# A change to a kernel

A Trainium2 kernel in raw Bass. Each change is traced through the code before it is run; then its result is given, and at the end why.

## The inputs

From the reference program:

~~~python
kernel_name = 'mk_pixart_seq_d4_seqx_r4_4a2764'
~~~

The reference program's inputs, by name, type and shape:

~~~text
x: float32 [2, 1024, 256]
cond_1024: float32 [2, 256]
ctx_1024: float32 [2, 77, 256]
mask_BxS2_bf1: bool [2, 77]
mask_SxS_bk0: bool [1024, 1024]
L0_xcond_adaLN_W: float32 [256, 2304]
L0_xcond_adaLN_b: float32 [2304]
L0_xcond_norm1_w: float32 [256]
L0_xcond_qkv_W: float32 [256, 768]
L0_xcond_attn_out_W: float32 [256, 256]
L0_xcond_normc_w: float32 [256]
L0_xcond_cq_W: float32 [256, 256]
L0_xcond_ck_W: float32 [256, 256]
L0_xcond_cv_W: float32 [256, 256]
L0_xcond_co_W: float32 [256, 256]
L0_xcond_norm2_w: float32 [256]
L0_xcond_mlp_W1: float32 [256, 1024]
L0_xcond_mlp_b1: float32 [1024]
L0_xcond_mlp_W2: float32 [1024, 256]
L0_xcond_mlp_b2: float32 [256]
L1_xcond_W_mod: float32 [256, 1536]
L1_xcond_b_mod: float32 [1536]
L1_xcond_W_qkv: float32 [256, 768]
L1_xcond_b_qkv: float32 [768]
L1_xcond_W_proj: float32 [256, 256]
L1_xcond_b_proj: float32 [256]
L1_xcond_W_qc: float32 [256, 256]
L1_xcond_b_qc: float32 [256]
L1_xcond_W_kvc: float32 [256, 512]
L1_xcond_b_kvc: float32 [512]
L1_xcond_W_cproj: float32 [256, 256]
L1_xcond_b_cproj: float32 [256]
L1_xcond_W_mlp1: float32 [256, 1024]
L1_xcond_b_mlp1: float32 [1024]
L1_xcond_W_mlp2: float32 [1024, 256]
L1_xcond_b_mlp2: float32 [256]
L2_xcond_w_ada: float32 [256, 2304]
L2_xcond_b_ada: float32 [2304]
L2_xcond_w_qkv: float32 [256, 768]
L2_xcond_b_qkv: float32 [768]
L2_xcond_w_so: float32 [256, 256]
L2_xcond_b_so: float32 [256]
L2_xcond_w_q: float32 [256, 256]
L2_xcond_b_q: float32 [256]
L2_xcond_w_kv: float32 [256, 512]
L2_xcond_b_kv: float32 [512]
L2_xcond_w_co: float32 [256, 256]
L2_xcond_b_co: float32 [256]
L2_xcond_w_m1: float32 [256, 2048]
L2_xcond_b_m1: float32 [2048]
L2_xcond_w_m2: float32 [1024, 256]
L2_xcond_b_m2: float32 [256]
L3_xcond_ln1_w: float32 [512, 256]
L3_xcond_ln1_b: float32 [512]
L3_xcond_ln2_w: float32 [512, 256]
L3_xcond_ln2_b: float32 [512]
L3_xcond_ln3_w: float32 [512, 256]
L3_xcond_ln3_b: float32 [512]
L3_xcond_qkv_w: float32 [768, 256]
L3_xcond_sa_out_w: float32 [256, 256]
L3_xcond_q_w: float32 [256, 256]
L3_xcond_k_w: float32 [256, 256]
L3_xcond_v_w: float32 [256, 256]
L3_xcond_ca_out_w: float32 [256, 256]
L3_xcond_ffn_w1: float32 [1024, 256]
L3_xcond_ffn_b1: float32 [1024]
L3_xcond_ffn_w2: float32 [256, 1024]
L3_xcond_ffn_b2: float32 [256]
~~~

## The kernel

This version passes the check below. Parts that the changes do not touch are left out, as marked.

~~~python
from contextlib import ExitStack
import numpy as np
import concourse.bass as bass
from concourse import mybir
BATCH, TOKENS, FEAT = 2, 1024, 256
HEADS, HEAD = 16, 16
CTX = 77
HIDDEN = 1024
TOPK = 16
WINDOW, SHIFT = 128, 64
P = 128
KF = FEAT // P
TILES = TOKENS // P
GROUP = 4
GROUPS = HEADS // GROUP
BLOCK = 512
BLOCKS = TOKENS // BLOCK
PARTS = 6 * HEAD
ROWS = PARTS + 3
PART_OF = {"q": (0, 0, 0, 1, 1, 2), "k": (0, 1, 2, 0, 1, 0)}
VCOLS = 2 * HEAD
A_SLOTS, B_SLOTS, RING = 2, 3, 3
LEAD = 10
NEG = -float(2.0 ** 100)
GONE = -3.0e38
LAYERS = [
    dict(name="L0", eps=1e-5, rope=512, cross_rope=0, mask=True, kind="full", silu_cond=False, act="tanh",
         mod=["adaLN_W"], gates=(2, 5, 8), norms=[(1, 0), (4, 3), (7, 6)]),
    dict(name="L1", eps=1e-6, rope=0, cross_rope=0, mask=False, kind="full", silu_cond=True, act="tanh",
         gates=(2, None, 5), norms=[(1, 0), None, (4, 3)]),
    dict(name="L2", eps=1e-6, rope=0, cross_rope=0, mask=False, kind="window", silu_cond=True, act="swiglu",
         gates=(2, 5, 8), norms=[(1, 0), (4, 3), (7, 6)]),
    dict(name="L3", eps=1e-5, rope=1024, cross_rope=1024, mask=False, kind="full", silu_cond=False, act="erf",
         gates=(None, None, None), norms=[(0, 1), (0, 1), (0, 1)]),
]
NORMS = [(l, i) for l, cfg in enumerate(LAYERS) for i in range(3) if cfg["norms"][i] is not None]
NCOLS = len(NORMS) * 2 * KF
class Step(dict):
    def __getattr__(self, name):
        return self[name]
    def __setattr__(self, name, value):
        self[name] = value
def plan():
    steps = []
    count = dict(m=0, a=1, b=0, c=0, split=0, pv=0, xn=0, xadd=0, group=0, q=0, k=0, od=0, gate=0,
                 ost=0, stats=0, topk=0, mid=0)
    all_groups = []
    turned_topk = []
# ... lines 49 to 52 left out
    def take(kind, n=1):
        count[kind] += n
        return count[kind] - n
    def add(kind, **kw):
        s = Step(kind=kind, **kw)
        steps.append(s)
        return s
    def norm_steps(l, i):
        last = []
        for b in range(BATCH):
            n = take("stats")
            add("stats", l=l, i=i, b=b, stats=n, xadd=count["xadd"])
            for blk in range(BLOCKS):
                s = add("norm", l=l, i=i, b=b, blk=blk, b0=take("b", KF), xn=take("xn"), stats=n)
                turned.append(s.b0 + KF)
                s.xn_b = turned[-3] if len(turned) > 2 else 0
            last.append(s.b0 + KF - 1)
        return last
    def project(l, which, b, hh, blk, ht, rope, whiches_cross):
        s = add("project", l=l, which=which, b=b, hh=hh, blk=blk, ht=ht, bn=take("b"), rope=rope,
                split=take("split"), width=BLOCK, cross=whiches_cross,
                before=projected[which] // BLOCKS)
        projected[which] += 1
        return s
    def rotate(s):
        if s.rope:
            s.an = take("a")
            add("rotate", of=s)
        add("split", of=s)
        if s.blk == BLOCKS - 1:
            buf = s.which
            take(buf)
            add("scratch", of=s)
    def attention(l, cross, ht):
        cfg = LAYERS[l]
        kind = "topk" if cross and cfg["kind"] == "window" else "cross" if cross else cfg["kind"]
        whiches = ("q",) if cross else ("q", "k")
        first, second = [], []
        groups = []
        for n in range(BATCH * GROUPS):
            g = Step(l=l, cross=cross, akind=kind, b=n // GROUPS, g=n % GROUPS, local=n, n=take("group"))
            g.m = take("m") if kind != "topk" else None
# ... lines 95 to 97 left out
        def projection_items(b, hh):
            return [("project", b, hh, w, blk) for w in whiches for blk in range(BLOCKS)]
        spread = {"full": {0: [(0, 1)], 1: [(1, 0)], 2: [(1, 1)]},
                  "window": {0: [(0, 1)], 1: [(1, 0)], 2: [(1, 1)]},
                  "cross": {0: [(0, 1), (1, 0)], 1: [(1, 1)]},
                  "topk": {0: [(0, 1)], 1: [(1, 0), (1, 1)]}}[kind]
        first += projection_items(0, 0) + [("flush",)]
        for g in groups:
            first.append(("load", g))
            units = {"full": GROUP * TILES, "window": GROUP, "cross": TILES // 2, "topk": 0}[kind]
# ... lines 108 to 116 left out
            if kind != "topk":
# ... lines 118 to 126 left out
        pos = 0
        emitted = {}
        unsplit = []
        def do_first():
            nonlocal pos
            item = first[pos]
            pos += 1
            if item[0] == "project":
                _, b, hh, which, blk = item
                s = project(l, which, b, hh, blk, ht[b], cfg["cross_rope" if cross else "rope"], cross)
                if unsplit:
                    rotate(unsplit.pop())
                unsplit.append(s)
                return 0
            if item[0] == "flush":
                rotate(unsplit.pop())
                return 0
            if item[0] == "load":
                g = item[1]
                g.written = {w: count[w] for w in whiches}
                g.before = all_groups[g.n - RING] if g.n >= RING else None
                filled[g.slot] += len(whiches)
                g.filled = filled[g.slot]
                add("load", g=g)
                return 0
            if item[0] == "first":
                _, g, u = item
                add("first", g=g, u=u, an=take("a"))
                g.last_a = count["a"] - 1
                return 1
            g = item[1]
            g.max_b = take("b")
            maxima[g.slot] += 1
            g.max_filled = maxima[g.slot]
            add("max", g=g, m=g.m)
            emitted[g.n] = True
            return 0
        def run_first(units, until=None):
            nonlocal pos
            done = 0
            while pos < len(first):
                if until is not None:
                    if until in emitted:
                        return
                elif done >= units:
                    if first[pos][0] not in ("max", "project", "flush"):
                        return
                done += do_first()
        per_group = {"full": GROUP * TILES, "window": GROUP, "cross": TILES // 2, "topk": 0}[kind]
        total_steps = BLOCKS * (TILES if kind == "full" else 1)
        per_step = per_group // total_steps if per_group else 0
        lead = LEAD if kind == "full" else per_group
        if kind == "topk":
            while pos < len(first) and not (first[pos][0] == "load" and first[pos][1].local >= 2):
                do_first()
        else:
            run_first(0, until=groups[0].n)
            run_first(lead)
# ... lines 185 to 187 left out
        def tick():
            for item in list(late):
                item[0] -= 1
                if item[0] <= 0:
                    late.remove(item)
                    item[1]()
        def emit_pv():
            nonlocal pending
            if pending is None:
                return
            s = pending
            pending = None
            take("pv")
            if s.kt == 0:
                s.g.cn = take("c")
            s.cn = s.g.cn
            add("pv", of=s)
            if s.last:
                s.ost = take("ost")
                add("out_stage", of=s)
        def turn_topk():
            nonlocal pending
            if not unturned:
                return
            k = unturned.pop()
            k.bn = take("b", 2)
            k.ep_b = turned_topk[-1] if turned_topk else 0
            turned_topk.append(k.bn + 2)
            add("topk_turn", of=k)
            if k.t == TILES // BLOCKS // 2 - 1:
                k.of.last_b = count["b"] - 1
                pending = k.of
                emit_pv()
        unturned = []
        def out_of(g):
            s = add("dense", l=l, b=g.b, hh=g.g // 2, n=take("od"), ost=g.ost_last, akind=kind)
            late.append([1, lambda: add("reciprocal", of=s)])
            late.append([3 if kind == "full" else 2, lambda: add("normalise", of=s)])
            if g.g == GROUPS - 1:
                def out():
                    for u in range(TILES // 2):
                        add("out", l=l, cross=cross, b=g.b, u=u, an=take("a"), od=count["od"], xadd=take("xadd"),
                            gate=gates_seen)
                late.append([6 if kind == "full" else 3, out])
        for item in second:
            if item[0] == "v":
                g = item[1]
                emit_pv()
# ... lines 236 to 239 left out
            elif item[0] == "second":
                _, g, qh, kt, last = item
                if kind == "topk":
                    while pos < len(first) and not (first[pos][0] == "load" and first[pos][1].local > g.local + 1):
# ... lines 244 to 247 left out
                if kind == "topk":
                    for t in range(TILES // BLOCKS // 2):
                        k = add("topk", of=s, g=g, qh=qh, t=t, an=take("a"), n=take("topk"))
# ... lines 251 to 260 left out
                if kind != "topk":
                    pending = s
                tick()
            else:
                g = item[1]
                if kind == "topk":
                    turn_topk()
                emit_pv()
                g.ost_last = count["ost"] - 1
                g.pv_last = count["pv"] - 1
                if g.g % 2 == 1:
                    out_of(g)
# ... lines 273 to 275 left out
    for l, cfg in enumerate(LAYERS):
# ... lines 277 to 307 left out
        def down(h):
            for u in range(BLOCK // P // 2):
                add("down", l=l, b=h.b, blk=h.blk, u=u, an=take("a"), xadd=take("xadd"), par=h.par,
                    hid_b=h.hid_b, hid_a=h.hid_a, gate=gates_seen)
            if l == len(LAYERS) - 1:
                add("store", b=h.b, blk=h.blk, xadd=count["xadd"])
# ... lines 314 to 324 left out
def blocks_kernel(nc, ins, out):
    f32, bf16, u8 = mybir.dt.float32, mybir.dt.bfloat16, mybir.dt.uint8
    ALU, ACT, AX = mybir.AluOpType, mybir.ActivationFunctionType, mybir.AxisListType
    steps, total = plan()
    ctx = ExitStack()
    with ctx:
        def sb(name, shape, dt=f32):
            return ctx.enter_context(nc.sbuf_tensor(name, shape, dt))
        def sem(name):
            return ctx.enter_context(nc.semaphore(name))
        X = sb("x_tok", [P, BATCH * TILES, FEAT])
        HT = sb("h_feat", [P, KF, BATCH, TOKENS])
        RINGS = sb("rings", [P, 2, RING * GROUP * TOKENS // 2])
        Q6 = RINGS[:, 0, :].bitcast(bf16).rearrange("p (s h t) -> p s h t", s=RING, h=GROUP)
        K6 = RINGS[:, 1, :].bitcast(bf16).rearrange("p (s h t) -> p s h t", s=RING, h=GROUP)
        KC = RINGS[:, 1, :].bitcast(bf16).rearrange("p (s t) -> p s t", s=RING)[:, :, 0:HEADS * 80]\
            .rearrange("p s (h t) -> p s h t", t=80)
        WORK = sb("work", [P, 5120])
        RAW = WORK[:, 0:1024].rearrange("p (s t) -> p s t", s=2)
        ROT = WORK[:, 1024:1536]
        CTN = WORK[:, 1536:1536 + KF * BATCH * CTX].rearrange("p (k t) -> p k t", k=KF)
        SPLIT = {w: WORK[:, o:o + 1536].bitcast(bf16).rearrange("p (j t) -> p j t", j=3)
                 for w, o in (("q", 2048), ("k", 3584))}
        HID = [RINGS[:, 0, 0:4096].rearrange("p (j t) -> p j t", j=HIDDEN // P),
               WORK[:, 0:4096].rearrange("p (j t) -> p j t", j=HIDDEN // P)]
        VA = sb("v_and_ones", [P, TILES, HEADS, VCOLS])
        PT = sb("probs", [P, 2, GROUP, BLOCK])
        XN = PT[:, 0, :, :].rearrange("p (s c) t -> p s (c t)", s=2).rearrange("p s (c t) -> p s c t", t=FEAT)
        OST = sb("out_stage", [P, 2, BLOCK])
        DEN = sb("denominators", [P, TOKENS])
        GW = DEN[:, 0:KF * FEAT].rearrange("p (k f) -> p k f", k=KF)
        WR = sb("w_mlp", [P, 8192])
        MASKT = WR[:, 0:4096].bitcast(bf16).rearrange("p (t q) -> p t q", t=TILES)
        MASKQ = WR[:, 4096:8192].bitcast(bf16).rearrange("p (t q) -> p t q", t=TILES)
        W2 = WR[:, 4096:6144].rearrange("p (k f) -> p k f", k=HIDDEN // P)
        ROPE_L3 = WR[:, 6144:8192].rearrange("p (c t) -> p c t", c=2)
        NSC = 2 * GROUP * CTX
        TS = WR[:, 6144:6144 + 2 * NSC].rearrange("p (s i k) -> p s i k", s=2, k=CTX)
        EP = WR[:, 6144 + 2 * NSC:6144 + 3 * NSC].rearrange("p (i k) -> p i k", k=CTX)
        S3 = RINGS[:, 1, 4096:4096 + 2 * NSC].rearrange("p (s i k) -> p s i k", s=2, k=CTX)
        WQKV = sb("w_qkv", [P, KF, 3 * FEAT])
        WO = sb("w_out", [P, KF, FEAT])
        WCQ = sb("w_cross_q", [P, KF, FEAT])
        WCKV = sb("w_cross_kv", [P, KF, 2 * FEAT])
        MISC = sb("rope0_or_context", [P, 1024])
        ROPE_L0 = MISC[:, :].rearrange("p (c t) -> p c t", c=2)
        CTOK = MISC[0:CTX, 0:512].rearrange("p (b f) -> p b f", b=BATCH)
        CNRM = MISC[0:CTX, 512:1024].rearrange("p (b f) -> p b f", b=BATCH)
        GB = sb("gates", [P, BATCH, 2, FEAT])
        TMP = sb("branch_out", [P, 2, FEAT])
        BB = sb("row_biases", [P, 3, FEAT])
        CTXT = sb("ctx_feat", [P, KF, BATCH * CTX])
        IDF = sb("ident_f", [P, P])
        IDB = sb("ident_b", [P, P], bf16)
        ROTM = sb("rot_matrix", [P, P])
        COND = sb("cond", [P, 2, KF, BATCH])
        MODC = sb("mod_cols", [P, NCOLS, BATCH])
        MODB = sb("mod_bias_and_weight", [P, 2, NCOLS])
        COLS = sb("bias_cols", [P, 4, 24])
        STAT = sb("bn_stats", [P, TILES, 6])
        MV = sb("mean_var", [P, BATCH, TILES, 2])
        RSTD = sb("rstd", [P, BATCH, TILES])
        NM = sb("row_max", [P, 2, GROUP * TILES])
        NT = sb("neg_max", [GROUP * TILES, 2, P])
        MS = sb("neg_max_parts", [GROUP * TILES, 2, 3, P], bf16)
        JUNK = sb("masked_scores", [P, TOKENS], bf16)
        M8 = WORK[:, 1848:1976].rearrange("p (s i k) -> p s i k", s=2, k=8)
        M8B = WORK[:, 1976:2040].rearrange("p (i k) -> p i k", k=8)
        MROW = WORK[0:1, 1848:1848 + CTX].bitcast(bf16).rearrange("p (b t) -> p b t", b=BATCH)
        MCOL = sb("kv_mask_col", [CTX, BATCH])
        ONE = WORK[0:1, 1928:1928 + P // 2].bitcast(bf16)
        PA = ctx.enter_context(nc.psum_tensor("ring_a", [P, A_SLOTS, 1024], f32))
        PB = ctx.enter_context(nc.psum_tensor("ring_b", [P, B_SLOTS, BLOCK], f32))
        PC = ctx.enter_context(nc.psum_tensor("ring_c", [P, BLOCK], f32))
        QK_SCR = {w: nc.dram_tensor(f"scr_{w}", [BATCH, HEADS, 6, HEAD, TOKENS], bf16, kind="Internal").ap()
                  for w in "qk"}
        KC_SCR = nc.dram_tensor("scr_ctx_k", [HEADS, 6, HEAD, BATCH * CTX], bf16, kind="Internal").ap()
        MX_SCR = nc.dram_tensor("scr_max", [2, 3, GROUP * TILES, P], bf16, kind="Internal").ap()
        R_SCR = nc.dram_tensor("scr_recip", [2, 8, TOKENS], f32, kind="Internal").ap()
        O_SCR = nc.dram_tensor("scr_out", [BATCH, HEADS, VCOLS, TOKENS], f32, kind="Internal").ap()
        a_full, a_evac = sem("ring_a_filled"), sem("ring_a_evacuated")
        b_full, b_evac = sem("ring_b_filled"), sem("ring_b_evacuated")
        c_evac = sem("ring_c_evacuated")
# ... lines 408 to 410 left out
        k_ones, mask_ready = sem("k_ones_ready"), sem("mask_bias_ready")
# ... lines 412 to 422 left out
        od_in, norm_done, x_add = sem("dense_out_in"), sem("out_normalised"), sem("residual_added")
        tk_sel, tk_arg, tk_exp = sem("top_k_marked"), sem("top_k_arguments"), sem("top_k_exps")
# ... lines 425 to 427 left out
        def bcast(ap, n):
            return ap.unsqueeze(1).broadcast_to([ap.shape[0], n, ap.shape[-1]])
        def w1_view(l):
            n = 2 * HIDDEN if LAYERS[l]["act"] == "swiglu" else HIDDEN
            return WR[:, 0:KF * n].rearrange("p (k f) -> p k f", k=KF)
        def mod_col(l, i, s, kf):
            return (NORMS.index((l, i)) * 2 + s) * KF + kf
        rope_of = {0: ROPE_L0, 3: ROPE_L3}
        def rope_cols(s, c):
            t = rope_of[s.l][:, c, :]
            if s.which == "ck":
                return bcast(t[:, 0:CTX], BATCH)
            at = (s.blk * BLOCK) % s.rope
            return t[:, at:at + BLOCK]
        def tok_view(ap, s):
            return ap[:, 0:s.width].rearrange("p (b t) -> p b t", b=BATCH) if s.which == "ck" else ap[:, 0:s.width]
        def keys_of(g):
            return CTX if g.cross else P
        block = ctx.enter_context(nc.Block())
        @block.sync
        def _(sp):
            def weight(name, dst, src):
                sp.dma_start(dst, src).then_inc(w_in[name], 16)
            def kp(w):
                return w.rearrange("(k p) f -> p k f", p=P)
            def row(v):
                return v.rearrange("(o f) -> o f", o=1).broadcast_to([P, v.shape[0]])
# ... lines 455 to 461 left out
            MODW = RINGS[:, :, :].rearrange("p a t -> p (a t)")[:, 0:KF * NCOLS // KF * FEAT]\
# ... lines 463 to 573 left out
        def _(pe):
            def need_a(n):
                if n >= A_SLOTS:
                    pe.wait_ge(a_evac, n - A_SLOTS + 1)
                return PA[:, n % A_SLOTS, :]
            def need_b(n):
                if n >= B_SLOTS:
                    pe.wait_ge(b_evac, n - B_SLOTS + 1)
                return PB[:, n % B_SLOTS, :]
            mm = nc.tensor.matmul
            MODW = RINGS[:, :, :].rearrange("p a t -> p (a t)")[:, 0:KF * NCOLS // KF * FEAT]\
# ... lines 585 to 597 left out
            for s in steps:
# ... lines 599 to 665 left out
                elif s.kind in ("first", "topk"):
                    g = s.g
                    pe.wait_ge(ring_in[g.slot], 16 * g.filled)
                    if g.cross:
                        pe.wait_ge(kc_in, 32 * (g.l + 1))
# ... lines 671 to 676 left out
                    elif g.akind == "window":
                        for w in range(TILES):
                            last = mm(ps[:, w * P:(w + 1) * P], Q6[0:PARTS, g.slot, s.u, w * P:(w + 1) * P],
                                      K6[0:PARTS, g.slot, s.u, w * P:(w + 1) * P], start=True, stop=True)
                    else:
                        pair = s.u if s.kind == "first" else s.qh * 2 + s.t
# ... lines 683 to 694 left out
                elif s.kind == "max":
                    pe.wait_ge(a_evac, s.g.last_a + 1)
                    nc.tensor.transpose(need_b(s.g.max_b)[0:GROUP * TILES, 0:P], NM[:, s.m % 2, :], IDF[:])\
                        .then_inc(b_full, 1)
                elif s.kind == "scores":
                    s, h0, bn = s.of, s.h0, s.bn
                    g = s.g
                    pe.wait_ge(max_in[g.slot], 16 * g.max_filled)
                    pe.wait_ge(k_ones, 2 if g.l == 3 else 1)
                    if g.akind == "full" and LAYERS[g.l]["mask"]:
                        pe.wait_ge(mask_ready, 4)
                    q0 = s.qh * BLOCK
                    for h in (h0, h0 + 1):
                        ps = need_b(bn + h - h0)
                        if g.akind == "full":
                            masked = LAYERS[g.l]["mask"]
                            if masked:
                                mm(ps[:, :], IDB[:], MASKT[:, s.kt, q0:q0 + BLOCK], start=True, stop=False)
                            last = mm(ps[:, :], K6[0:ROWS, g.slot, h, s.kt * P:(s.kt + 1) * P],
                                      Q6[0:ROWS, g.slot, h, q0:q0 + BLOCK], start=not masked, stop=True)
                        elif g.akind == "window":
                            for i in range(BLOCK // WINDOW):
                                w = q0 + i * P
                                last = mm(ps[:, i * P:(i + 1) * P], K6[0:ROWS, g.slot, h, w:w + P],
                                          Q6[0:ROWS, g.slot, h, w:w + P], start=True, stop=True)
                        else:
                            last = mm(ps[0:CTX, :], KC[0:ROWS, g.b, g.g * GROUP + h, 0:CTX],
                                      Q6[0:ROWS, g.slot, h, q0:q0 + BLOCK], start=True, stop=True)
                        last.then_inc(b_full, 1)
                elif s.kind == "topk_turn":
                    k = s.of
                    pe.wait_ge(tk_exp, k.n + 1)
                    for t in range(2):
                        ps = need_b(k.bn + t)
                        for h in range(GROUP):
                            last = nc.tensor.transpose(ps[0:CTX, h * P:(h + 1) * P], EP[:, t * GROUP + h, :], IDF[:])
                        last.then_inc(b_full, 1)
                elif s.kind == "pv":
                    s = s.of
                    g, n = s.g, keys_of(s.g)
                    pe.wait_ge(b_evac, s.last_b + 1)
                    pe.wait_ge(a_evac, s.v_a + 1)
                    if s.kt == 0 and s.cn:
                        pe.wait_ge(c_evac, s.cn)
# ... lines 739 to 782 left out
        def _(act):
            def from_b(n):
                act.wait_ge(b_full, n + 1)
                return PB[:, n % B_SLOTS, :]
# ... lines 787 to 790 left out
            for s in steps:
# ... lines 792 to 827 left out
                elif s.kind == "max":
                    ps = from_b(s.g.max_b)
                    if s.m >= 2:
                        act.wait_ge(max_split, s.m - 1)
                    f(NT[:, s.m % 2, :], ps[0:GROUP * TILES, 0:P], ACT.Copy, scale=-1.0).then_inc(b_evac, 1)
                elif s.kind == "scores":
                    s, h0, bn = s.of, s.h0, s.bn
                    n = keys_of(s.g)
                    for h in (h0, h0 + 1):
                        ps = from_b(bn + h - h0)
                        if s.pv >= 2:
                            act.wait_ge(pv_done, s.pv - 1)
                        kw = dict(bias=MCOL[:, s.g.b:s.g.b + 1]) if s.g.cross and LAYERS[s.g.l]["mask"] else {}
                        f(PT[0:n, s.pv % 2, h, :], ps[0:n, :], ACT.Exp, **kw).then_inc(b_evac, 1)
                elif s.kind == "topk_turn":
                    k = s.of
                    act.wait_ge(tk_arg, k.n + 1)
                    f(EP, EP, ACT.Exp).then_inc(tk_exp, 1)
                    if k.of.pv >= 2:
                        act.wait_ge(pv_done, k.of.pv - 1)
                    for t in range(2):
                        ps = from_b(k.bn + t)
                        at = (k.t * 2 + t) * P
                        f(PT[0:CTX, k.of.pv % 2, :, at:at + P], ps[0:CTX, :].rearrange("p (h t) -> p h t", h=GROUP),
                          ACT.Copy).then_inc(b_evac, 1)
                elif s.kind == "out_stage":
                    s = s.of
                    act.wait_ge(pv_done, s.pv + 1)
                    if s.ost >= 2:
                        act.wait_ge(ost_out[s.ost % 2], 16 * (s.ost // 2))
                    f(OST[:, s.ost % 2, :], PC[:, :], ACT.Copy).then_inc(c_evac, 1)
                elif s.kind == "up":
                    ps = from_b(s.bn)
                    fn = {"tanh": ACT.Gelu_apprx_tanh, "erf": ACT.Gelu, "swiglu": ACT.Silu}[LAYERS[s.l]["act"]]
                    f(HID[s.par][:, s.j, :], ps, fn, bias=COLS[:, s.l, 8 + s.j:9 + s.j]).then_inc(b_evac, 1)
        @block.vector
        def _(dve):
            chain = [0]
            def link(ins_):
                chain[0] += 1
                ins_.then_inc(dve_step, 1)
                dve.wait_ge(dve_step, chain[0])
            def from_a(n):
                dve.wait_ge(a_full, n + 1)
                return PA[:, n % A_SLOTS, :]
            v = nc.vector
            def variance(var, eps):
                v.tensor_scalar(var, var, eps, None, ALU.add).then_inc(stats_ready, 1)
            def rstd(y, var, t, n):
                dve.wait_ge(rstd_ready, n + 1)
                link(v.reciprocal(y, y))
                link(v.tensor_tensor(t, y, y, ALU.mult))
                link(v.tensor_tensor(t, t, var, ALU.mult))
                link(v.tensor_scalar(t, t, -0.5, 1.5, ALU.mult, ALU.add))
                link(v.tensor_tensor(y, y, t, ALU.mult))
# ... lines 883 to 901 left out
            for s in steps:
# ... lines 903 to 967 left out
                elif s.kind in ("v", "ctx_v"):
# ... lines 969 to 975 left out
                    for t in range(nt):
                        bias = BB[0:n, 2, :].rearrange("p (h d) -> p h d", h=HEADS)
                        last = v.tensor_tensor(dst[:, t], src[:, t], bias, ALU.add)
                    last.then_inc(a_evac, 1)
                elif s.kind == "first":
                    g = s.g
                    ps = from_a(s.an)
                    if g.akind == "full" and LAYERS[g.l]["mask"]:
                        dve.wait_ge(mask_ready, 4)
                        h, t = s.u // TILES, s.u % TILES
                        dve.wait_ge(a_evac, s.an)
                        v.tensor_tensor_reduce(out=JUNK[:], in0=ps, in1=MASKQ[:, t, :], scale=1.0, scalar=-3.4e38,
                                               op0=ALU.add, op1=ALU.max, accum_out=NM[:, g.m % 2, s.u:s.u + 1])\
                            .then_inc(a_evac, 1)
                    elif g.akind == "full":
                        v.tensor_reduce(NM[:, g.m % 2, s.u:s.u + 1], ps, AX.X, ALU.max).then_inc(a_evac, 1)
                    elif g.akind == "window":
                        v.tensor_reduce(NM[:, g.m % 2, s.u * TILES:(s.u + 1) * TILES],
                                        ps.rearrange("p (w k) -> p w k", k=P), AX.X, ALU.max).then_inc(a_evac, 1)
                    else:
                        o = NM[:, g.m % 2, :].rearrange("p (h q) -> p q h", h=GROUP)
                        i_ = ps.rearrange("p (q h k) -> p q h k", q=2, k=P)
                        for t in range(2):
                            last = v.tensor_reduce(o[:, 2 * s.u + t, :], i_[:, t, 0:GROUP, 0:CTX], AX.X, ALU.max)
                        last.then_inc(a_evac, 1)
                elif s.kind == "topk":
                    p2 = s.n % 2
                    ps = from_a(s.an).rearrange("p (q h k) -> p q h k", q=2, k=P)
                    if s.n >= 2:
                        dve.wait_ge(tk_arg, s.n - 1)
                    for t in range(2):
                        last = v.tensor_copy(TS[:, p2, t * GROUP:(t + 1) * GROUP, :], ps[:, t, 0:GROUP, 0:CTX])
                    last.then_inc(a_evac, 1)
                    dve.wait_ge(a_evac, s.an + 1)
                    for i in range(8):
                        last = v.max(M8[:, p2, i, :], TS[:, p2, i, :])
# ... lines 1012 to 1018 left out
                    for i in range(8):
                        last = v.match_replace(S3[:, p2, i, :], M8B[:, i, :], S3[:, p2, i, :], GONE)
                    last.then_inc(tk_sel, 1)
                    dve.wait_ge(tk_sel, s.n + 1)
                elif s.kind == "reciprocal":
                    s = s.of
                    dve.wait_ge(den_in, 16 * (s.n + 1))
                    v.reciprocal(DEN[:, 0:TOKENS // HEAD], DEN[:, 0:TOKENS // HEAD]).then_inc(recip_done, 1)
                elif s.kind == "normalise":
                    s = s.of
                    dve.wait_ge(od_in, s.need)
                    v.tensor_tensor(HT[:, s.hh, s.b, :], HT[:, s.hh, s.b, :], DEN[:], ALU.mult).then_inc(norm_done, 1)
                elif s.kind in ("out", "down"):
# ... lines 1032 to 1046 left out
        def _(pool):
            chain = [0]
            def link(ins_):
                chain[0] += 1
                ins_.then_inc(pool_step, 1)
                pool.wait_ge(pool_step, chain[0])
# ... lines 1053 to 1055 left out
            for n, (dst, src) in enumerate(((MASKT, raw[:, 0:2048].bitcast(u8).rearrange("p (t q) -> p t q", t=TILES)),
# ... lines 1057 to 1059 left out
                (g_.tensor_scalar(dst, src, -1.0, -NEG, ALU.add, ALU.mult)
                 .then_inc(mask_ready, 1))
                pool.wait_ge(mask_ready, n + 1)
            pool.wait_ge(a_evac, 1)
            g_.memset(K6[PARTS:P, :, :, :], 1.0).then_inc(k_ones, 1)
            pool.wait_ge(k_ones, 1)
            for s in steps:
                if s.kind == "gate":
                    if s.l == 2 and s.i == 2:
                        g_.memset(K6[PARTS:P, 2, :, :], 1.0).then_inc(k_ones, 1)
                        pool.wait_ge(k_ones, 2)
                elif s.kind == "max":
                    p2 = s.m % 2
                    pool.wait_ge(b_evac, s.g.max_b + 1)
                    r, parts = NT[:, p2, :], MS[:, p2]
                    link(g_.tensor_copy(parts[:, 0, :], r))
                    link(g_.tensor_tensor(out=r, in0=r, in1=parts[:, 0, :], op=ALU.subtract))
                    link(g_.tensor_copy(parts[:, 1, :], r))
                    g_.tensor_tensor(out=parts[:, 2, :], in0=r, in1=parts[:, 1, :], op=ALU.subtract)\
                        .then_inc(max_split, 1)
                    pool.wait_ge(max_split, s.m + 1)
                    pool.dma_start(MX_SCR[p2].rearrange("j r t -> r j t"), MS[:, p2]).then_inc(mx_out, 16)
                    pool.wait_ge(mx_out, 16 * (s.m + 1))
                    pool.dma_start(Q6[PARTS:ROWS, s.g.slot].rearrange("p h t -> p (h t)"),
                                   MX_SCR[p2].rearrange("j r t -> j (r t)")).then_inc(max_in[s.g.slot], 16)
                elif s.kind == "topk":
                    p2 = s.n % 2
                    pool.wait_ge(tk_sel, s.n + 1)
                    link(g_.tensor_scalar(S3[:, p2], S3[:, p2], GONE * 0.9, -1.0e30, ALU.is_gt, ALU.mult))
                    if s.n:
                        pool.wait_ge(b_full, s.ep_b)
                    m = M8[:, p2, :, 0:1].broadcast_to([P, 8, CTX])
                    link(g_.tensor_tensor(out=EP, in0=TS[:, p2], in1=m, op=ALU.subtract))
                    g_.tensor_tensor(out=EP, in0=EP, in1=S3[:, p2], op=ALU.add).then_inc(tk_arg, 1)
                    pool.wait_ge(tk_arg, s.n + 1)
                elif s.kind in ("out", "down"):
                    i = 2 if s.kind == "down" else int(s.cross)
                    pool.wait_ge(a_evac, s.an + 1)
                    if LAYERS[s.l]["gates"][i] is not None:
                        pool.wait_ge(gate_ready, s.gate)
                        link(g_.tensor_tensor(out=TMP[:], in0=TMP[:], in1=bcast(GB[:, s.b, 1, :], 2), op=ALU.add))
                    t0 = s.b * TILES + (s.blk * 4 if s.kind == "down" else 0) + s.u * 2
                    g_.tensor_tensor(out=X[:, t0:t0 + 2, :], in0=X[:, t0:t0 + 2, :], in1=TMP[:], op=ALU.add)\
                        .then_inc(x_add, 1)
                    pool.wait_ge(x_add, s.xadd + 1)
def kernel(**inputs):
    import concourse.bacc as bacc
# ... lines 1107 to 1110 left out
    def cols(v):
        return v.reshape(-1, P).T
    def rope_table(n, repeat):
        inv = 1.0 / 10000.0 ** (np.arange(0, HEAD, 2, dtype=f32) / f32(HEAD))
        ang = np.outer(np.concatenate([inv, inv]), np.arange(n, dtype=f32)).astype(f32)
        sign = np.concatenate([-np.ones(HEAD // 2), np.ones(HEAD // 2)])[:, None]
        return np.stack([np.tile(np.cos(ang), (8, 1)), np.tile(np.sin(ang) * sign, (8, 1))], 1).astype(f32)
# ... lines 1118 to 1120 left out
    L = {l: (lambda n, l=l: a[f"L{l}_xcond_{n}"]) for l in range(4)}
# ... lines 1122 to 1180 left out
    for name, v in d.items():
        v = np.ascontiguousarray(v)
        arrays["in_" + name] = v
        aps[name] = nc.dram_tensor("in_" + name, v.shape, mybir.dt.from_np(v.dtype), kind="ExternalInput").ap()
    out = nc.dram_tensor("out_x", (BATCH, TOKENS, FEAT), mybir.dt.float32, kind="ExternalOutput").ap()
# ... lines 1186 to 1189 left out
~~~

## The check

Each version is built for the chip and then run in the instruction-level simulator with its race detector on. The run must end, and the outputs must be finite and agree with the reference within bounds. A version can fail by a data race, a semaphore race, a deadlock, NaN or inf, wrong values, a read of memory that it has not written, or a refusal by the build. The simulator fills memory that was never written with NaN and refuses most reads of bytes that still belong to an earlier tile. The race detector takes semaphore waits and drains, with what follows from them, as order. Queue order serves between TensorE's matmuls and transposes, except in the row-tile case below; on another engine it does not order a compute instruction's write after an earlier compute instruction's read, whatever the distance. It also counts as data races, when nothing orders them, two engines on one PSUM bank and 32-partition quadrant, reads included; two matmuls from different row tiles of one tiling mode into one bank and quadrant; and two Pool instructions in which different Q7 cores both read or both write the same 16 partitions, the cores being counted from each operand's start partition. A wait on an engine's compute instruction covers its earlier compute instructions. Most reads of SBUF or PSUM bytes last written under another tensor's name are refused, padding included.

## Change 1, to the kernel above

~~~diff
--- before.py
+++ after.py
@@ -43,7 +43,7 @@
 def plan():
     steps = []
     count = dict(m=0, a=1, b=0, c=0, split=0, pv=0, xn=0, xadd=0, group=0, q=0, k=0, od=0, gate=0,
-                 ost=0, stats=0, topk=0, mid=0)
+                 ost=0, stats=0, topk=0, mid=0, sel=0)
     all_groups = []
     turned_topk = []
     projected = dict(q=0, k=0)
@@ -85,26 +85,26 @@
             add("scratch", of=s)
     def attention(l, cross, ht):
         cfg = LAYERS[l]
-        kind = "topk" if cross and cfg["kind"] == "window" else "cross" if cross else cfg["kind"]
+        kind = "cross" if cross else cfg["kind"]
+        select = cross and cfg["kind"] == "window"
+        direct = kind != "full"
         whiches = ("q",) if cross else ("q", "k")
         first, second = [], []
         groups = []
         for n in range(BATCH * GROUPS):
             g = Step(l=l, cross=cross, akind=kind, b=n // GROUPS, g=n % GROUPS, local=n, n=take("group"))
-            g.m = take("m") if kind != "topk" else None
+            g.select = select
+            g.m = None if direct else take("m")
             g.slot = g.n % RING
             groups.append(g)
             all_groups.append(g)
         def projection_items(b, hh):
             return [("project", b, hh, w, blk) for w in whiches for blk in range(BLOCKS)]
-        spread = {"full": {0: [(0, 1)], 1: [(1, 0)], 2: [(1, 1)]},
-                  "window": {0: [(0, 1)], 1: [(1, 0)], 2: [(1, 1)]},
-                  "cross": {0: [(0, 1), (1, 0)], 1: [(1, 1)]},
-                  "topk": {0: [(0, 1)], 1: [(1, 0), (1, 1)]}}[kind]
+        spread = {0: [(0, 1)], 1: [(1, 0)], 2: [(1, 1)]}
         first += projection_items(0, 0) + [("flush",)]
         for g in groups:
             first.append(("load", g))
-            units = {"full": GROUP * TILES, "window": GROUP, "cross": TILES // 2, "topk": 0}[kind]
+            units = 0 if direct else GROUP * TILES
             items = [i for b, hh in spread.get(g.local, []) for i in projection_items(b, hh)]
             gap = max(1, units // len(items)) if items else 1
             for u in range(units):
@@ -114,7 +114,7 @@
             first += items
             if g.local in spread:
                 first.append(("flush",))
-            if kind != "topk":
+            if not direct:
                 first.append(("max", g))
         for g in groups:
             if g.g == 0 and not cross:
@@ -172,16 +172,13 @@
                     if first[pos][0] not in ("max", "project", "flush"):
                         return
                 done += do_first()
-        per_group = {"full": GROUP * TILES, "window": GROUP, "cross": TILES // 2, "topk": 0}[kind]
-        total_steps = BLOCKS * (TILES if kind == "full" else 1)
-        per_step = per_group // total_steps if per_group else 0
-        lead = LEAD if kind == "full" else per_group
-        if kind == "topk":
+        per_step = GROUP // BLOCKS
+        if direct:
             while pos < len(first) and not (first[pos][0] == "load" and first[pos][1].local >= 2):
                 do_first()
         else:
             run_first(0, until=groups[0].n)
-            run_first(lead)
+            run_first(LEAD)
         vlast = count["a"] - 1
         pending = None
         late = []
@@ -211,14 +208,20 @@
                 return
             k = unturned.pop()
             k.bn = take("b", 2)
-            k.ep_b = turned_topk[-1] if turned_topk else 0
             turned_topk.append(k.bn + 2)
             add("topk_turn", of=k)
             if k.t == TILES // BLOCKS // 2 - 1:
                 k.of.last_b = count["b"] - 1
                 pending = k.of
                 emit_pv()
+                if k.of.qh == BLOCKS - 1:
+                    end_of(k.g)
         unturned = []
+        def end_of(g):
+            g.ost_last = count["ost"] - 1
+            g.pv_last = count["pv"] - 1
+            if g.g % 2 == 1:
+                out_of(g)
         def out_of(g):
             s = add("dense", l=l, b=g.b, hh=g.g // 2, n=take("od"), ost=g.ost_last, akind=kind)
             late.append([1, lambda: add("reciprocal", of=s)])
@@ -232,6 +235,8 @@
         for item in second:
             if item[0] == "v":
                 g = item[1]
+                if direct:
+                    turn_topk()
                 emit_pv()
                 for u in range(2):
                     add("v", l=l, b=g.b, u=u, an=take("a"), pv=count["pv"], ht=ht[g.b])
@@ -239,15 +244,19 @@
                 vlast = count["a"] - 1
             elif item[0] == "second":
                 _, g, qh, kt, last = item
-                if kind == "topk":
-                    while pos < len(first) and not (first[pos][0] == "load" and first[pos][1].local > g.local + 1):
+                if direct:
+                    while qh == 0 and pos < len(first) and not (
+                            first[pos][0] == "load" and first[pos][1].local > g.local + 2):
                         do_first()
                 elif g.n not in emitted:
                     run_first(0, until=g.n)
                 s = Step(g=g, qh=qh, kt=kt, last=last, v_a=vlast)
-                if kind == "topk":
+                if direct:
                     for t in range(TILES // BLOCKS // 2):
-                        k = add("topk", of=s, g=g, qh=qh, t=t, an=take("a"), n=take("topk"))
+                        k = add("topk", of=s, g=g, qh=qh, t=t, an=take("a"), n=take("topk"),
+                                sel=take("sel") if select else None,
+                                before=turned_topk[-1] if turned_topk else 0)
+                        k.before_turn = unturned[0] if unturned else None
                         turn_topk()
                         unturned.append(k)
                 else:
@@ -258,18 +267,16 @@
                     run_first(per_step - per_step // 2)
                     emit_pv()
                 s.pv = take("mid")
-                if kind != "topk":
+                if not direct:
                     pending = s
                 tick()
             else:
                 g = item[1]
-                if kind == "topk":
-                    turn_topk()
-                emit_pv()
-                g.ost_last = count["ost"] - 1
-                g.pv_last = count["pv"] - 1
-                if g.g % 2 == 1:
-                    out_of(g)
+                if not direct:
+                    emit_pv()
+                    end_of(g)
+        if direct:
+            turn_topk()
         while late:
             tick()
     gates_seen = 0
@@ -361,6 +368,8 @@
         NSC = 2 * GROUP * CTX
         TS = WR[:, 6144:6144 + 2 * NSC].rearrange("p (s i k) -> p s i k", s=2, k=CTX)
         EP = WR[:, 6144 + 2 * NSC:6144 + 3 * NSC].rearrange("p (i k) -> p i k", k=CTX)
+        EX = RINGS[:, 1, 4096:4096 + 2 * NSC].rearrange("p (s i k) -> p s i k", s=2, k=CTX)
+        EW = WR[:, 0:2048].rearrange("p (s k) -> p s k", s=2)
         S3 = RINGS[:, 1, 4096:4096 + 2 * NSC].rearrange("p (s i k) -> p s i k", s=2, k=CTX)
         WQKV = sb("w_qkv", [P, KF, 3 * FEAT])
         WO = sb("w_out", [P, KF, FEAT])
@@ -675,11 +684,12 @@
                             last = mm(ps[:, half * BLOCK:(half + 1) * BLOCK], Q6[0:PARTS, g.slot, h, t * P:(t + 1) * P],
                                       K6[0:PARTS, g.slot, h, half * BLOCK:(half + 1) * BLOCK], start=True, stop=True)
                     elif g.akind == "window":
-                        for w in range(TILES):
-                            last = mm(ps[:, w * P:(w + 1) * P], Q6[0:PARTS, g.slot, s.u, w * P:(w + 1) * P],
-                                      K6[0:PARTS, g.slot, s.u, w * P:(w + 1) * P], start=True, stop=True)
+                        for i in range(8):
+                            h, w = 2 * s.t + i // 4, s.qh * BLOCK + i % 4 * P
+                            last = mm(ps[:, i * P:(i + 1) * P], Q6[0:PARTS, g.slot, h, w:w + P],
+                                      K6[0:PARTS, g.slot, h, w:w + P], start=True, stop=True)
                     else:
-                        pair = s.u if s.kind == "first" else s.qh * 2 + s.t
+                        pair = s.qh * 2 + s.t
                         if g.l == 0:
                             pe.wait_ge(mask_ready, 4)
                         for t in range(2):
@@ -700,34 +710,30 @@
                     s, h0, bn = s.of, s.h0, s.bn
                     g = s.g
                     pe.wait_ge(max_in[g.slot], 16 * g.max_filled)
-                    pe.wait_ge(k_ones, 2 if g.l == 3 else 1)
-                    if g.akind == "full" and LAYERS[g.l]["mask"]:
+                    pe.wait_ge(k_ones, g.l + 1)
+                    if LAYERS[g.l]["mask"]:
                         pe.wait_ge(mask_ready, 4)
                     q0 = s.qh * BLOCK
                     for h in (h0, h0 + 1):
                         ps = need_b(bn + h - h0)
-                        if g.akind == "full":
-                            masked = LAYERS[g.l]["mask"]
-                            if masked:
-                                mm(ps[:, :], IDB[:], MASKT[:, s.kt, q0:q0 + BLOCK], start=True, stop=False)
-                            last = mm(ps[:, :], K6[0:ROWS, g.slot, h, s.kt * P:(s.kt + 1) * P],
-                                      Q6[0:ROWS, g.slot, h, q0:q0 + BLOCK], start=not masked, stop=True)
-                        elif g.akind == "window":
-                            for i in range(BLOCK // WINDOW):
-                                w = q0 + i * P
-                                last = mm(ps[:, i * P:(i + 1) * P], K6[0:ROWS, g.slot, h, w:w + P],
-                                          Q6[0:ROWS, g.slot, h, w:w + P], start=True, stop=True)
-                        else:
-                            last = mm(ps[0:CTX, :], KC[0:ROWS, g.b, g.g * GROUP + h, 0:CTX],
-                                      Q6[0:ROWS, g.slot, h, q0:q0 + BLOCK], start=True, stop=True)
+                        masked = LAYERS[g.l]["mask"]
+                        if masked:
+                            mm(ps[:, :], IDB[:], MASKT[:, s.kt, q0:q0 + BLOCK], start=True, stop=False)
+                        last = mm(ps[:, :], K6[0:ROWS, g.slot, h, s.kt * P:(s.kt + 1) * P],
+                                  Q6[0:ROWS, g.slot, h, q0:q0 + BLOCK], start=not masked, stop=True)
                         last.then_inc(b_full, 1)
                 elif s.kind == "topk_turn":
                     k = s.of
                     pe.wait_ge(tk_exp, k.n + 1)
                     for t in range(2):
                         ps = need_b(k.bn + t)
-                        for h in range(GROUP):
-                            last = nc.tensor.transpose(ps[0:CTX, h * P:(h + 1) * P], EP[:, t * GROUP + h, :], IDF[:])
+                        for i in range(4):
+                            if k.g.akind == "window":
+                                last = nc.tensor.transpose(ps[:, i * P:(i + 1) * P],
+                                                           EW[:, k.n % 2, (t * 4 + i) * P:(t * 4 + i + 1) * P], IDF[:])
+                            else:
+                                e = EP if k.g.select else EX[:, k.n % 2]
+                                last = nc.tensor.transpose(ps[0:CTX, i * P:(i + 1) * P], e[:, t * GROUP + i, :], IDF[:])
                         last.then_inc(b_full, 1)
                 elif s.kind == "pv":
                     s = s.of
@@ -837,19 +843,25 @@
                         ps = from_b(bn + h - h0)
                         if s.pv >= 2:
                             act.wait_ge(pv_done, s.pv - 1)
-                        kw = dict(bias=MCOL[:, s.g.b:s.g.b + 1]) if s.g.cross and LAYERS[s.g.l]["mask"] else {}
-                        f(PT[0:n, s.pv % 2, h, :], ps[0:n, :], ACT.Exp, **kw).then_inc(b_evac, 1)
+                        f(PT[0:n, s.pv % 2, h, :], ps[0:n, :], ACT.Exp).then_inc(b_evac, 1)
                 elif s.kind == "topk_turn":
                     k = s.of
-                    act.wait_ge(tk_arg, k.n + 1)
-                    f(EP, EP, ACT.Exp).then_inc(tk_exp, 1)
+                    if k.g.select:
+                        act.wait_ge(tk_arg, k.sel + 1)
+                    else:
+                        act.wait_ge(a_evac, k.an + 1)
+                    e = EW[:, k.n % 2] if k.g.akind == "window" else EP if k.g.select else EX[:, k.n % 2]
+                    f(e, e, ACT.Exp).then_inc(tk_exp, 1)
                     if k.of.pv >= 2:
                         act.wait_ge(pv_done, k.of.pv - 1)
                     for t in range(2):
                         ps = from_b(k.bn + t)
-                        at = (k.t * 2 + t) * P
-                        f(PT[0:CTX, k.of.pv % 2, :, at:at + P], ps[0:CTX, :].rearrange("p (h t) -> p h t", h=GROUP),
-                          ACT.Copy).then_inc(b_evac, 1)
+                        if k.g.akind == "window":
+                            f(PT[:, k.of.pv % 2, 2 * k.t + t, :], ps, ACT.Copy).then_inc(b_evac, 1)
+                        else:
+                            at = (k.t * 2 + t) * P
+                            f(PT[0:CTX, k.of.pv % 2, :, at:at + P], ps[0:CTX, :].rearrange("p (h t) -> p h t", h=GROUP),
+                              ACT.Copy).then_inc(b_evac, 1)
                 elif s.kind == "out_stage":
                     s = s.of
                     act.wait_ge(pv_done, s.pv + 1)
@@ -987,22 +999,26 @@
                         v.tensor_tensor_reduce(out=JUNK[:], in0=ps, in1=MASKQ[:, t, :], scale=1.0, scalar=-3.4e38,
                                                op0=ALU.add, op1=ALU.max, accum_out=NM[:, g.m % 2, s.u:s.u + 1])\
                             .then_inc(a_evac, 1)
-                    elif g.akind == "full":
+                    else:
                         v.tensor_reduce(NM[:, g.m % 2, s.u:s.u + 1], ps, AX.X, ALU.max).then_inc(a_evac, 1)
-                    elif g.akind == "window":
-                        v.tensor_reduce(NM[:, g.m % 2, s.u * TILES:(s.u + 1) * TILES],
-                                        ps.rearrange("p (w k) -> p w k", k=P), AX.X, ALU.max).then_inc(a_evac, 1)
-                    else:
-                        o = NM[:, g.m % 2, :].rearrange("p (h q) -> p q h", h=GROUP)
-                        i_ = ps.rearrange("p (q h k) -> p q h k", q=2, k=P)
-                        for t in range(2):
-                            last = v.tensor_reduce(o[:, 2 * s.u + t, :], i_[:, t, 0:GROUP, 0:CTX], AX.X, ALU.max)
-                        last.then_inc(a_evac, 1)
+                elif s.kind == "topk" and not s.g.select:
+                    p2 = s.n % 2
+                    n = P if s.g.akind == "window" else CTX
+                    ps = from_a(s.an).rearrange("p (q h k) -> p q h k", q=2, k=P)[:, :, 0:GROUP, 0:n]
+                    e = (EW[:, p2].rearrange("p (i k) -> p i k", k=P) if n == P else EX[:, p2])
+                    for t in range(2):
+                        last = v.tensor_reduce(NM[:, p2, t * 4:t * 4 + 4], ps[:, t], AX.X, ALU.max)
+                    link(last)
+                    dve.wait_ge(b_full, s.before)
+                    for t in range(2):
+                        m = NM[:, p2, t * 4:t * 4 + 4].unsqueeze(2).broadcast_to([P, 4, n])
+                        last = v.tensor_tensor(e[:, t * 4:t * 4 + 4, :], ps[:, t], m, ALU.subtract)
+                    last.then_inc(a_evac, 1)
                 elif s.kind == "topk":
-                    p2 = s.n % 2
+                    p2 = s.sel % 2
                     ps = from_a(s.an).rearrange("p (q h k) -> p q h k", q=2, k=P)
-                    if s.n >= 2:
-                        dve.wait_ge(tk_arg, s.n - 1)
+                    if s.sel >= 2:
+                        dve.wait_ge(tk_arg, s.sel - 1)
                     for t in range(2):
                         last = v.tensor_copy(TS[:, p2, t * GROUP:(t + 1) * GROUP, :], ps[:, t, 0:GROUP, 0:CTX])
                     last.then_inc(a_evac, 1)
@@ -1019,7 +1035,7 @@
                     for i in range(8):
                         last = v.match_replace(S3[:, p2, i, :], M8B[:, i, :], S3[:, p2, i, :], GONE)
                     last.then_inc(tk_sel, 1)
-                    dve.wait_ge(tk_sel, s.n + 1)
+                    dve.wait_ge(tk_sel, s.sel + 1)
                 elif s.kind == "reciprocal":
                     s = s.of
                     dve.wait_ge(den_in, 16 * (s.n + 1))
@@ -1065,9 +1081,10 @@
             pool.wait_ge(k_ones, 1)
             for s in steps:
                 if s.kind == "gate":
-                    if s.l == 2 and s.i == 2:
+                    if s.l < 3 and s.i == 2:
+                        pool.wait_ge(x_add, s.xadd)
                         g_.memset(K6[PARTS:P, 2, :, :], 1.0).then_inc(k_ones, 1)
-                        pool.wait_ge(k_ones, 2)
+                        pool.wait_ge(k_ones, s.l + 2)
                 elif s.kind == "max":
                     p2 = s.m % 2
                     pool.wait_ge(b_evac, s.g.max_b + 1)
@@ -1082,16 +1099,16 @@
                     pool.wait_ge(mx_out, 16 * (s.m + 1))
                     pool.dma_start(Q6[PARTS:ROWS, s.g.slot].rearrange("p h t -> p (h t)"),
                                    MX_SCR[p2].rearrange("j r t -> j (r t)")).then_inc(max_in[s.g.slot], 16)
-                elif s.kind == "topk":
-                    p2 = s.n % 2
-                    pool.wait_ge(tk_sel, s.n + 1)
+                elif s.kind == "topk" and s.g.select:
+                    p2 = s.sel % 2
+                    pool.wait_ge(tk_sel, s.sel + 1)
                     link(g_.tensor_scalar(S3[:, p2], S3[:, p2], GONE * 0.9, -1.0e30, ALU.is_gt, ALU.mult))
-                    if s.n:
-                        pool.wait_ge(b_full, s.ep_b)
+                    if s.before_turn is not None:
+                        pool.wait_ge(b_full, s.before_turn.bn + 2)
                     m = M8[:, p2, :, 0:1].broadcast_to([P, 8, CTX])
                     link(g_.tensor_tensor(out=EP, in0=TS[:, p2], in1=m, op=ALU.subtract))
                     g_.tensor_tensor(out=EP, in0=EP, in1=S3[:, p2], op=ALU.add).then_inc(tk_arg, 1)
-                    pool.wait_ge(tk_arg, s.n + 1)
+                    pool.wait_ge(tk_arg, s.sel + 1)
                 elif s.kind in ("out", "down"):
                     i = 2 if s.kind == "down" else int(s.cross)
                     pool.wait_ge(a_evac, s.an + 1)
~~~

### Trace

1. Diff, in order.
- `plan`: adds `sel`; window and cross become `direct`, and only full groups take `m`, `first`, `max`.
- `turn_topk` and the new `end_of`: turning, PV and output bookkeeping run across group ends. Loads lead by two groups.
- `EX` = RINGS[:,1,4096:5328]; `EW` = WR[:,0:2048].
- PE: window scores come out query by key; `k_ones` threshold `g.l + 1`; window transposes.
- ACT: Exp on `EW`/`EP`/`EX`, waiting `tk_arg` or `a_evac`; the MCOL bias is gone.
- DVE: non-select `topk` takes maxima into NM and subtracts; select uses `sel`.
- Pool: ones refilled after layers 0, 1, 2 behind `x_add`; EP wait through `before_turn`.

2. Layout. RINGS has 3*4*1024/2 = 6144 words per half. K6 slot 2 is words 4096:6144. EX needs 2*616 = 1232 words, ending at 5328, in bounds. KC uses slots `g.b` = 0 and 1, bf16 0:1280 of each, so it misses slot 2. EW is 2*1024 words. No tensor grows.

3. Window indexing. `i` 0..7 gives h = 2*s.t + i//4 and w = qh*512 + i%4*128. Trip i=0, t=0, qh=0: head 0, column 0. i=5, t=1, qh=1: head 3, w=640. i=7: head 3, w=896. DVE splits 1024 as q=2, h=4, k=128, so `ps[:, t]` holds one head's four windows. The transpose reads `(t*4+i)*P` and writes `i*P`; ACT copies to `PT[:, pv%2, 2*k.t+t, :]`, keys on partitions and queries along columns. The indices agree. Cross uses pair = qh*2+t and `at=(k.t*2+t)*P`, also matching.

4. Can EX or EW be overwritten while PE still reads it? DVE waits `b_full >= s.before`. Topk 0: before is 0, with no user. Topk 1: topk 0 is not yet turned, and the other slot is written. Topk 2: the last turned is topk 0, so the wait is bn(0)+2, exactly its two increments of `b_full`. Topk 31 waits for 29's. PE waited `tk_exp` for that item, so ACT's in-place Exp is covered too.

5. Maxima. Two reductions write NM[:,p2,0:8]; `link(last)` waits, covering the earlier one. Is NM rewritten at n+2 under an earlier read? PE's `need_a(an+2)` waits `a_evac >= an+1`, which DVE posts after the subtractions, and DVE then waits `a_full`. The loop closes. The last full group's `max` transpose precedes the cross matmul on PE, and the `a_full` wait covers it. Each subtraction has one PSUM input and one SBUF input, legal by the Trainium skill on PSUM. Both PSUM reads precede the increment that frees the two banks.

6. Turn counts. `k.t == 1` ends an item; its `pv` is filled in before the engines' blocks are emitted. t=1 turns at the next item, the next `v`, or the final `turn_topk()`. On batch change, turning precedes `add("v", pv=count["pv"])`. `end_of` runs when qh=1 has been turned, so `ost_last` and `pv_last` include it. The final turn precedes draining `late`.

7. Could the lead of two deadlock? At local 0 load 2 is added; at local 1, load 3, whose slot was local 0's; at local 5, load 7. Load 3 comes in the plan before local 0's last turn. If SP waits there for `pv_last`, that PV needs PE, DVE, ACT, loaded rings and output-stage DMA from two stages back. Those DMA steps are earlier: ost 1 waits for none, and ost 3 needs ost 1, added before load 4. DVE's reciprocal comes after that turn. No cycle appears. SP's lines themselves are left out.

8. The ones. EX destroys rows 96:128 of slot 2. Increments: start 1, layer 0 makes 2, layer 1 makes 3, layer 2 makes 4. L0 scores want 1, L1 want 2, L3 want 4; L2 has no `scores`. Pool's own waits at the refills are 2, 3, 4. Are EX reads ordered before the refill? If the gate's `xadd` is the count after cross outputs, `x_add` follows DVE's evacuation of the output matmul, which follows all EX transposes on PE. The gate construction is left out; the former L2 refill had to follow the cross stage, since S3 occupies the same words.

9. L2 has no `k_ones` reader: does the layer 1 refill race S3? Pool waits for the memset before later `x_add` increments, and the next layer's statistics carry `xadd`, their wait being in lines left out. That dependency also precedes the L2 scores DVE must receive through `a_full`. No printed gap is shown.

10. Does L0 cross lose its mask? The MCOL bias goes, yet the shared cross branch still has `if g.l == 0: pe.wait_ge(mask_ready, 4)`, and MROW and ONE remain. The following matmul lines are left out. That branch previously fed both maxima and selection, and the wait points to a mask row added on PE. Then max and exp both see masked scores: finite, and exp gives zero there.

11. Selection. Sel 0: `before_turn` None, EP has no earlier reader. Sel 1: `unturned[0]` is sel 0, whose `bn` is set right after; Pool waits bn+2. Across a group end the pending item is still there, so the chain holds. `tk_arg` and `tk_sel` use `sel`, counting from 0, while `tk_exp` uses global `n`, incremented by ACT for every kind. Each count has one producer engine.

12. EW lies in WR[0:2048], under the L2 first MLP weight WR[0:4096]. Does that DMA land before or during window attention? Its issue lines are left out. In L0 the mask fills WR[0:8192], so there the weight cannot be loaded before full attention ends; the same placement in L2 would make EW safe. L1's PE reads of WR precede L2 activations by the residual chain. This stays the main unverified ordering.

13. PT and B ring. ACT waits `pv_done >= pv-1` before rewriting PT's parity, and PV waits `b_evac >= last_b+1`. Bn and bn+1 use distinct slots of three, ACT freeing them in order. PE writes and ACT reads different banks at once.

14. Weighing. No fault follows from printed lines. The riskiest printed access is DVE's rewrite of EX/EW, closed by `dve.wait_ge(b_full, s.before)`. The remaining exposure is a race between the L2 weight load and EW, then a missing `xadd` on the gate step, both in left-out lines. The forecast is a pass.

Verdict before the run: it passes the check (chance of passing: 70 in 100).

### Result

The version passed the check.

## Why change 1 passed

A near version failed with a data race:

~~~text
RaceCondition: Single-core race (core 0)
READ(v_and_ones) without proper synchronization with prior op WRITE(v_and_ones) which is DVE instruction #1940, but this READ is only synchronized with DVE instructions through #1939.
Prior Instruction I-30845 : DVE TensorTensor wait:S[ring_a_filled]>=679 out=[dt.float32@v_and_ones_set+2048:[[4096, 128], [32, 16], [1, 16]]] in=[dt.float32@ring_a_set:[[2048, 128], [1, 256]], dt.float32@row_biases_set+512:[[768, 128], [1, 256]]] op=AluOpType.add 
[cut]
~~~

From that version to this one:

~~~diff
--- before.py
+++ after.py
@@ -236,4 +236,6 @@
             if item[0] == "v":
                 g = item[1]
+                if direct:
+                    turn_topk()
                 emit_pv()
                 for u in range(2):
~~~

The weakest place is the batch change in a `direct` stage. An item's PV is added only when its last piece is turned, and that turn is now held back past the group's end. At a `v` item, the last window item of batch 0 is still in `unturned`, so `emit_pv()` alone finds nothing pending.

The passing version first runs `if direct:` / `turn_topk()`. That turn has `k.t` = 1, so it adds the old batch's PV before `add("v", ..., pv=count["pv"], ...)`. The count carried by the V steps then includes it. Its own wait, `pe.wait_ge(a_evac, s.v_a + 1)`, uses the `vlast` recorded when the item was made, which is right only while that V is the current one.

Without the two lines, the new V steps come first and the old PV follows with the old `v_a`. The message fits: a DVE add of `row_biases` writes `v_and_ones` at offset 2048, which is tile 4 (4 × 16 × 32), the first tile of the second V step if each `u` writes four. The reader is ordered only through DVE #1939, one short of #1940. The message does not name the reader; it is likely that late PV. The ordering rule comes from the message and the stated check.

The trace in hindsight. The forecast was right. Step 6 decided it: "turning precedes `add("v", pv=count["pv"])`". It covered the order of the turn and the V steps but not the stale `v_a` in the PV's own wait, the side the near run's message shows. The last step ranked the EX/EW rewrite as riskiest instead; that reuse does close through `s.before`. One detail of step 7 is loose: `ost` counts on through all stages, so in a `direct` stage even the second output ("ost 1") waits on `ost_out`, for an output of an earlier stage; that adds no cycle. Steps 7, 8, 9, 10 and 12 rested partly on left-out lines: the SP waits, the gate step, the statistics wait, the mask row and the L2 weight load. The pass settles these for the simulator run: no deadlock, no detected race on EW or the ones, values within bounds. It settles nothing about a chip.

To carry over. When a software pipeline's last item is carried past a group's end, check that it is drained before any step that overwrites its operands, and that both its recorded wait value and the overwriter's count match the new order.
